# A change to a kernel

A Trainium2 kernel in raw Bass. Each change is traced through the code before it is run; then its result is given, and at the end why.

## The inputs

From the reference program:

~~~python
kernel_name = 'mk_prb_d4_jaxref_r8_f3f353'
~~~

The reference program's inputs, by name, type and shape:

~~~text
L0_attn_x: float32 [4, 256, 512]
L0_attn_wq: float32 [512, 512]
L0_attn_wk: float32 [512, 512]
L0_attn_wv: float32 [512, 512]
L0_attn_wo: float32 [512, 512]
L0_ffn_gate_qweight: int32 [64, 1376]
L0_ffn_gate_scales: float16 [4, 1376]
L0_ffn_gate_zeros: int32 [4, 172]
L0_ffn_up_qweight: int32 [64, 1376]
L0_ffn_up_scales: float16 [4, 1376]
L0_ffn_up_zeros: int32 [4, 172]
L0_ffn_down_qweight: int32 [172, 512]
L0_ffn_down_scales: float16 [11, 512]
L0_ffn_down_zeros: int32 [11, 64]
L1_attn_bv_q: float32 [4, 128]
L1_attn_bv_k: float32 [4, 128]
L1_attn_bv_v: float32 [4, 128]
L1_ffn_W: float32 [512, 512]
L1_ffn_b: float32 [512]
L1_ffn_A: float32 [64, 512]
L1_ffn_B: float32 [512, 64]
L1_ffn_gate_w: float32 [4, 512]
L1_ffn_gate_b: float32 [4]
L2_attn_Wqkv: float32 [6144, 512]
L2_attn_Wo: float32 [512, 4096]
L2_ffn_W_base: float32 [512, 512]
L2_ffn_b_base: float32 [512]
L2_ffn_A_w: float32 [16, 512]
L2_ffn_B_w: float32 [512, 16]
L2_ffn_router_w: float32 [8, 512]
L2_ffn_cores: float32 [8, 16, 16]
L3_attn_Wq: float32 [4096, 512]
L3_attn_bq: float32 [4096]
L3_attn_Wk: float32 [1024, 512]
L3_attn_bk: float32 [1024]
L3_attn_Wv: float32 [1024, 512]
L3_attn_bv: float32 [1024]
L3_attn_Wo: float32 [512, 4096]
L3_attn_M: float32 [8, 128, 128]
L3_attn_z: float32 [8, 128]
L3_ffn_weight_packed: int32 [131072]
L3_ffn_scale: float32 [512, 1]
L3_ffn_zero_point: float32 [512, 1]
L3_ffn_bias: float32 [512]
~~~

## The kernel

This version passes the check below. Parts that the changes do not touch are left out, as marked.

~~~python
def build_program(nc, d, out):
    from contextlib import ExitStack
    import concourse.bass as bass
    from concourse import mybir
    F32, F32R = mybir.dt.float32, mybir.dt.float32r
    BF16, F16, I32 = mybir.dt.bfloat16, mybir.dt.float16, mybir.dt.int32
    ACT, ALU, AXIS = mybir.ActivationFunctionType, mybir.AluOpType, mybir.AxisListType
    P = 128
    C = 512
    KT = C // P
    TOK = 1024
    TT = TOK // P
    SEQ = 256
    NB = TOK // SEQ
    RAW = 5
# ... lines 16 to 19 left out
    NF = 11
    KV2, D2 = 8, 128
    H3 = 8
    R1, E1 = 64, 4
    E2, R2 = 8, 16
    U_W1 = RAW
# ... lines 26 to 30 left out
    with ctx:
# ... lines 32 to 35 left out
        X = keep("X", [P, TT, C])
        XNH = keep("XNH", [P, KT, TOK], F32R)
        XNL = keep("XNL", [P, KT, TOK], F32R)
        raw = keep("raw", [P, RAW, C])
        ident = keep("ident", [P, P])
# ... lines 41 to 49 left out
        PS = ctx.enter_context(nc.psum_tensor("PS", [P, 8, C], F32))
        def phase():
            return ExitStack()
        def f32(ap):
            return ap.bitcast(F32)
        def sb(stack, name, shape, dt=F32):
            return stack.enter_context(nc.sbuf_tensor(name, list(shape), dt))
        LN = {}
        stats = keep("stats", [P, TT, 6])
        ln3_small = {n: keep(f"ln3_{n}", [P, TT, 2] if n == "mv" else [P, TT]) for n in ("mv", "var", "sd", "tmp", "rstd", "half")}
        table = keep("table", [P, 1])
        XNB, TB = 4, 3
        def ln_buffers(stack, l):
            LN[l] = dict(
                mv=sb(stack, f"ln{l}_mv", [P, TT, 2]),
                var=sb(stack, f"ln{l}_var", [P, TT]), sd=sb(stack, f"ln{l}_sd", [P, TT]),
                tmp=sb(stack, f"ln{l}_tmp", [P, TT]), rstd=sb(stack, f"ln{l}_rstd", [P, TT]),
                xn=sb(stack, f"ln{l}_xn", [P, XNB, C]))
        with phase() as early:
# ... lines 69 to 100 left out
            with phase() as mid:
# ... lines 102 to 109 left out
                vrow = sb(mid, "vrow", [P, 4, P])
                inv = sb(mid, "inv", [P, P])
                AG1 = sb(mid, "AG1", [P, KT, R1 + E1])
                BT1 = sb(mid, "BT1", [R1, C])
# ... lines 114 to 148 stand in the diff
            with phase() as st:
# ... lines 150 to 155 stand in the diff
            E_woL = sb(late, "E_woL", [P, 4, C], F32R)
            E_WH = [E_qkvH[:, u, :] for u in range(6)] + [E_woH[:, u, :] for u in range(4)]
            E_WL = [E_qkvL[:, u, :] for u in range(6)] + [E_woL[:, u, :] for u in range(4)]
            with phase() as st:
                with phase() as st2:
                    axr = sb(st2, "axr", [P, TT, R2 + E2])
                    e_m = sb(st2, "e_m", [P, TT])
                    e_p = sb(st2, "e_p", [P, TT, E2])
                    e_s = sb(st2, "e_s", [P, TT])
                    U2 = sb(st2, "U2", [P, TT, E2, R2])
                    UH = sb(st2, "UH", [P, TOK], F32R)
# ... lines 167 to 180 stand in the diff
                E_T = sb(st, "E_T", [P, 5, SEQ])
                E_sw = sb(st, "E_sw", [P, 5, SEQ])
# ... lines 183 to 189 left out
                PL = sb(st, "PL", [P, 3, C], F32R)
# ... lines 191 to 225 left out
        bias_in = sem("bias_in")
        ffn_ps = sem("ffn_ps")
        ffn_x = sem("ffn_x")
        raw_in = [sem(f"raw_in{r}") for r in range(RAW)]
        w_hi = sem("w_hi")
        w_lo = sem("w_lo")
# ... lines 232 to 238 stand in the diff
            eng.wait_ge(ln[name], sum(LN_PARTS[:l]) * PART[name] + n if name in PART else l * TT + n)
        def sems(prefix, names):
            return {n: sem(f"{prefix}_{n}") for n in names.split()}
        a = sems("a", "table init proj t1 t2 q hi lo tp ev vps vcp sc least exp rec pt pe pd pv inv rt r ot wo_ps x")
        def prepared(b, g, ago=0):
            v = g + 5 - ago
            at = b + v // G0
# ... lines 246 to 251 left out
        def quarter(b, g):
            at = {3: 0, 4: 1, 5: 2, 6: 3} if b == NB - 1 else {3: 0, 4: 1, 7: 2}
# ... lines 254 to 267 left out
        f = sems("f", "zin z zout in0 in1 q t w hi lo gu sg a i ih il dps acc x")
        c1 = sems("c", "abs al c v k1 lo_ps gate st sig mask pv xa lat_ps lat_cp")
        d2 = sems("d", "lo_ps c ax g_ps gh gl tp uh ul up x")
        e2 = sems("e", "sm sc least exp rec pn pt phi plo pv ohi olo pq pk sw vt t1 t2 q qhi qlo vtp vhi vlo wo x")
        g3 = sems("g", "in woin s12 s wsh wsl qps m e r sum nps rc mul tp hi lo wo xo out")
        def turns(n, lag):
            return not isinstance(n, int) or 0 <= n - lag < NB * H3
        block = ctx.enter_context(nc.Block())
# ... lines 276 to 282 stand in the diff
            eng.drain().then_inc(phase_done, 1)
            eng.wait_ge(phase_done, passed(n))
        def product3(o, sh, sl, mh, ml, first, last, **shared):
            nc.tensor.matmul(o, sl, mh, start=first, stop=False, **shared)
            nc.tensor.matmul(o, sh, ml, start=False, stop=False, **shared)
            return nc.tensor.matmul(o, sh, mh, start=False, stop=last, **shared)
        @block.sync
        def _(sp):
            def load_x(tiles):
                for tt in tiles:
                    sp.dma_start(X[:, tt, :], d["x"][tt]).then_inc(x_in[tt // 2], 16)
# ... lines 294 to 370 left out
        def _(pool):
            def rest(n, hi, lo, slot):
                pool.wait_ge(w_hi, n + 1)
                nc.gpsimd.tensor_tensor(lo, raw[:, slot, :], f32(hi), ALU.subtract).then_inc(w_lo, 1)
# ... lines 375 to 386 left out
            def rotate(unit):
                U = unit[0]
# ... lines 389 to 392 left out
            def stack_rests(unit):
                U, _, _, _, is_k = unit
                pool.wait_ge(a["hi"], U + 1)
                at = D0 if is_k else 2 * D0
                nc.gpsimd.tensor_tensor(STK[:, :, at:at + D0], A_q[:, :, :], STK[:, :, 0:D0], ALU.subtract).then_inc(a["lo"], 1)
# ... lines 398 to 408 left out
            def scale_tile(n, p):
                for c in range(3):
                    pool.wait_ge(f["t"], n * 3 + (c + 1))
                    if not isinstance(n, int) or n >= 1:
                        pool.wait_ge(f["lo"], n * 3 + (c - 2))
                    nc.gpsimd.tensor_tensor(F_w[:, c, :], F_t[:, c, :], scb[p][:, c, :], ALU.mult).then_inc(f["w"], 1)
            scale_tile(0, 0)
            nc.gpsimd.memset(inv[:, :], 1.0 / P).then_inc(a["init"], 1)
# ... lines 417 to 444 stand in the diff
            roots(2, 1)
            def l2_rest(g, u):
                rest(g * U_L2_G + (U_L2 + u), E_WH[u], E_WL[u], (U_L2 + u) % RAW)
# ... lines 448 to 450 left out
            for tt in range(TT):
                pool.wait_ge(ffn_x, TT + tt + 1)
                nc.gpsimd.tensor_tensor(X[:, tt, :], X[:, tt, :], b2[:, :], ALU.add).then_inc(bias_in, 1)
# ... lines 454 to 472 left out
            def sum_wo(h):
# ... lines 474 to 480 left out
                at = bass.ds(h, 1)
# ... lines 482 to 496 left out
            for tt in range(TT):
                pool.wait_ge(ffn_x, 2 * TT + tt + 1)
                nc.gpsimd.tensor_tensor(X[:, tt, :], X[:, tt, :], b3[:, :], ALU.add).then_inc(bias_in, 1)
# ... lines 500 to 502 left out
        def _(act):
            def copy(o, i, signal=None):
                ins = nc.scalar.activation(o, i, ACT.Copy)
                return ins.then_inc(signal, 1) if signal is not None else ins
            def head(slot, use, hi):
                act.wait_ge(raw_in[slot], use * 16)
                copy(hi, raw[:, slot, :], w_hi)
            def head_of(n, hi):
# ... lines 511 to 530 stand in the diff
                for u in units:
                    if u < RAW:
                        head_of(u, WQH[:, u, :])
                    else:
                        act.wait_ge(w0_in[u - RAW], 16)
                        copy(WQH[:, u, :], parts0[u], w0_hi)
            def roots(part, tiles):
                act.wait_ge(ln["var"], part + 1)
                nc.scalar.activation(LN[0]["sd"][:, tiles], LN[0]["var"][:, tiles], ACT.Sqrt).then_inc(ln["sd"], 1)
            def scale_rows(tt):
                act.wait_ge(nb_in, 1)
                after(act, ln["tp"], tt - XNB + 1)
                nc.scalar.activation(LN[0]["xn"][:, tt % XNB, :], X[:, tt, :], ACT.Identity, scale=LN[0]["rstd"][:, tt:tt + 1],
                                     bias=LN[0]["tmp"][:, tt:tt + 1]).then_inc(ln["xn"], 1)
            def take_rows(tt):
                act.wait_ge(ln["tp"], tt + 1)
                copy(XNH[:, :, tt * P:(tt + 1) * P], PS[:, tt % TB, :].rearrange("p (k t) -> p k t", k=KT), ln["hi"])
            def ffn_heads(n, p, weights):
                for c in weights:
# ... lines 550 to 556 stand in the diff
                copy((kT if is_k else qT)[:, 8 * half:8 * half + 8, tl * P:(tl + 1) * P],
                     PS[:, 6:8, :].rearrange("p e (n t) -> p (e n) t", n=4), a["ev"])
            def take_first(t):
                act.wait_ge(a["pt"], t * 2 - 1)
                after(act, a["pv"], t - 1)
                copy(A_pT[:, 0:4, :], PS[:, 5, :].rearrange("p (h t) -> p h t", h=4), a["pe"])
# ... lines 563 to 566 left out
            def exponentials(t, tb):
# ... lines 568 to 572 left out
                for h in range(4):
                    n, at = order(h), (h // 2) * SEQ
# ... lines 575 to 624 left out
            def ffn_gate(n, p):
                for h in range(2):
                    act.wait_ge(f["gu"], n * 2 + (h + 1))
                    if not isinstance(n, int) or n >= 1:
                        act.wait_ge(f["a"], n * 2 + (h - 1))
                    nc.scalar.activation(F_sg[:, h, :], PS[:, h, :], ACT.Sigmoid).then_inc(f["sg"], 1)
                if not isinstance(n, int) or n >= 2:
                    act.wait_ge(f["dps"], n * 8 - 8)
                for h in range(2):
                    act.wait_ge(f["i"], n * 2 + (h + 1))
                    copy(FIH[p][:, h * C:(h + 1) * C], F_i[:, h, :], f["ih"])
# ... lines 636 to 641 left out
            ffn_gate(0, 0)
            ffn_heads(1, 1, (2,))
            for t, name in [(bv, "bv"), (bvr, "bvr"), (AG1, "ag1"), (BT1, "bt1"), (b1, "b1"), (gb1, "gb1")]:
                act.dma_start(t[tuple(slice(None) for _ in t.shape)], d[name]).then_inc(small_in, 16)
            with act.Fori(0, (NF - 3) // 2) as i:
# ... lines 647 to 659 stand in the diff
                    for n in range(2):
                        act.wait_ge(c1["lat_ps"], n + 1)
                        copy(LAT[:, n * C:(n + 1) * C], PS[0:R1, 6 + n, :], c1["lat_cp"])
                act.wait_ge(c1["st"], b + 1)
                after(act, c1["pv"], 2 * b - 2)
                nc.scalar.activation(A1s[b % 2][:, :], PS[:, s:s + 3, :].rearrange("p n c -> p (n c)"), ACT.Sigmoid,
                                     scale=4.0 * P ** -0.5).then_inc(c1["sig"], 1)
                if b == 1:
                    dense_heads(U_WB2, W2H)
            load_table(ACT.Exp)
            def l2_heads(g, units):
                for u in units:
# ... lines 672 to 681 stand in the diff
                    l2_heads(0, range(tt - 2, tt - 1))
            act.wait_ge(d2["g_ps"], 1)
# ... lines 684 to 686 left out
            for n in range(2):
                act.wait_ge(d2["tp"], n + 1)
                copy(UH[:, n * C:(n + 1) * C], PS[:, n, :], d2["uh"])
            finish(act, 5)
            def take_rows3(tt):
                ln_wait(act, 3, "tp", tt + 1)
                copy(XNH[:, :, tt * P:(tt + 1) * P], PS[:, tt % TB, :].rearrange("p (k t) -> p k t", k=KT), ln["hi"])
            def l2_slot(g, j, step, one, two, first_heads=None, next_heads=None, more_heads=None, between=None):
# ... lines 695 to 701 left out
                if one:
                    for tb in range(2):
# ... lines 704 to 706 left out
                        for h in range(4):
                            at = (h % 2) * SEQ
# ... lines 709 to 786 left out
            def recall(b, heads):
                for h in heads:
# ... lines 789 to 794 left out
                    if turns(n, 2):
                        act.wait_ge(g3["tp"], n - 1)
# ... lines 797 to 802 left out
            finish(act, 8)
        @block.vector
        def _(dve):
# ... lines 806 to 846 stand in the diff
                V.tensor_tensor(X[:, tt, :], X[:, tt, :], PS[:, 4 + tt % 3, :], ALU.add).then_inc(ffn_x, 1)
            def statistics0(tiles):
                for tt in tiles:
                    if tt % 2 == 0:
                        dve.wait_ge(x_in[tt // 2], 32)
                    statistics(0, tt)
            def scales0(part, first, last):
                B, span = LN[0], slice(first, last)
                ln_wait(dve, 0, "stat", last)
                for tt in range(first, last):
                    V.bn_aggr(B["mv"][:, tt, :], stats[:, tt, :]).then_inc(ln["aggr"], 1)
                ln_wait(dve, 0, "aggr", last)
                V.tensor_scalar(B["var"][:, span], B["mv"][:, span, 1], 1e-5, 0.25, ALU.add, ALU.mult).then_inc(ln["var"], 1)
# ... lines 860 to 862 left out
                V.tensor_tensor(B["tmp"][:, span], B["tmp"][:, span], B["var"][:, span], ALU.mult).then_inc(ln["c"], 1)
                ln_wait(dve, 0, "c", part * 4 + 2)
                V.tensor_tensor(B["tmp"][:, span], B["tmp"][:, span], B["sd"][:, span], ALU.add).then_inc(ln["c"], 1)
# ... lines 866 to 868 left out
            def shifts0(first):
                B = LN[0]
                V.scalar_tensor_tensor(B["tmp"][:, first:TT], B["mv"][:, first:TT, 0], -1.0, B["rstd"][:, first:TT], ALU.mult, ALU.mult)\
                 .then_inc(nb_in, 1)
            def scale_rows0(tt):
                B = LN[0]
                V.tensor_scalar(B["xn"][:, tt, :], X[:, tt, :], B["mv"][:, tt, 0:1], B["rstd"][:, tt:tt + 1], ALU.subtract, ALU.mult)\
# ... lines 876 to 896 left out
            def unpack(n, p, weights=(0, 1, 2)):
                dve.wait_ge(f[f"in{p}"], in_count(n, p))
                for c in weights:
# ... lines 900 to 906 left out
                    V.tensor_tensor(F_t[:, c, :], F_q[:, :], zb[p][:, c, :], ALU.subtract).then_inc(f["t"], 1)
# ... lines 908 to 911 left out
                return n * (8 * LOADS) + (8 * LOADS if p else 16 * LOADS)
# ... lines 913 to 919 stand in the diff
                after(dve, a["q"], U)
                ps = PS[:, bank, 0:HALF].rearrange("p (h d) -> p h d", h=H0 // 2)
                half = D0 // 2
                for at in (0, half):
                    ins = V.tensor_tensor(A_sw[:, :, at:at + half], ps[:, :, half - at:D0 - at],
                                          rope0s[:, is_k, tl, at:at + half].unsqueeze(1).broadcast_to([P, H0 // 2, half]), ALU.mult)
                ins.then_inc(a["t2"], 1)
                V.tensor_tensor(A_T1[:, :, :], ps, rope0c[:, is_k, tl, :].unsqueeze(1).broadcast_to([P, H0 // 2, D0]), ALU.mult).then_inc(a["t1"], 1)
            def stack_heads(unit):
# ... lines 929 to 933 left out
                at = 2 * D0 if is_k else D0
                both = STK[:, :, 0:at + D0].rearrange("p h (n d) -> p h n d", d=D0)[:, :, 0:at // D0 + 1:at // D0, :]
                V.tensor_copy(both.bitcast(F32R), A_q[:, :, :].unsqueeze(2).broadcast_to([P, H0 // 2, 2, D0])).then_inc(a["hi"], 1)
# ... lines 937 to 940 left out
            def take_values(unit, n, bank=5, side=1):
                _, b, half, tl, _ = unit
# ... lines 943 to 1041 left out
            count = [0]
            def chain(ins, signal):
                count[0] += 1
                ins.then_inc(signal, 1)
                dve.wait_ge(signal, count[0])
# ... lines 1047 to 1078 left out
                        V.tensor_copy(F_acc[:, tt, :], share).then_inc(f["acc"], 1)
                    else:
                        V.tensor_tensor(F_acc[:, tt, :], F_acc[:, tt, :], share, ALU.add).then_inc(f["acc"], 1)
# ... lines 1082 to 1100 left out
            V.scalar_tensor_tensor(bv_abs[:, :], bv[:, :], -1.0, bv[:, :], ALU.mult, ALU.max).then_inc(c1["abs"], 1)
            value_bindings()
# ... lines 1103 to 1136 stand in the diff
                for tt in range(part * TP, (part + 1) * TP):
                    V.bn_aggr(B["mv"][:, tt, :], stats[:, tt, :]).then_inc(ln["aggr"], 1)
                ln_wait(dve, l, "aggr", (part + 1) * TP)
                V.tensor_scalar(B["var"][:, span], B["mv"][:, span, 1], 1e-5, 0.25, ALU.add, ALU.mult).then_inc(ln["var"], 1)
            def inverses(l, part):
                B, span = ln3_small, slice(part * TP, (part + 1) * TP)
                ln_wait(dve, l, "sd", part + 1)
                V.reciprocal(B["tmp"][:, span], B["sd"][:, span]).then_inc(ln["c"], 1)
                ln_wait(dve, l, "c", part * 4 + 1)
                V.tensor_tensor(B["tmp"][:, span], B["tmp"][:, span], B["var"][:, span], ALU.mult).then_inc(ln["c"], 1)
                ln_wait(dve, l, "c", part * 4 + 2)
                V.tensor_tensor(B["tmp"][:, span], B["tmp"][:, span], B["sd"][:, span], ALU.add).then_inc(ln["c"], 1)
                ln_wait(dve, l, "c", part * 4 + 3)
                V.reciprocal(B["rstd"][:, span], B["tmp"][:, span]).then_inc(ln["c"], 1)
                ln_wait(dve, l, "c", part * 4 + 4)
            def scale_rows(l, xn, tt):
                B = ln3_small
                if tt >= XNB:
                    ln_wait(dve, l, "tp", tt - XNB + 1)
                V.tensor_scalar(xn[:, tt % XNB, :], X[:, tt, :], B["mv"][:, tt, 0:1], B["rstd"][:, tt:tt + 1], ALU.subtract, ALU.mult)\
                 .then_inc(ln["xn"], 1)
            def row_rests(l, tt):
                ln_wait(dve, l, "hi", tt + 1)
# ... lines 1160 to 1165 stand in the diff
                w1 = A1s[b % 2][:, 1024:1536].rearrange("p (h t) -> p h t", h=4)
                seen = mask01[:, :].unsqueeze(1).broadcast_to([P, 4, P])
                V.tensor_tensor(w0, w0, seen, ALU.mult)
                V.tensor_tensor(w1, w1, seen, ALU.mult).then_inc(c1["mask"], 1)
            def add_heads(b, tb):
                tt = 2 * b + tb
                dve.wait_ge(c1["pv"], tt + 1)
                dve.wait_ge(bias_in, tt + 1)
                V.tensor_tensor(X[:, tt, :], X[:, tt, :], PS[:, 6 + tb, :], ALU.add).then_inc(c1["xa"], 1)
# ... lines 1175 to 1260 left out
                    V.tensor_tensor(W3L[:, k, :], t3[k], f32(W3H[:, k, :]), ALU.subtract).then_inc(f["lo"], 1)
            def l2_slot(g, j, step, one, two, final=False, between={}):
                i, q = g * NB + j, 1 - j % 2
                def maxima(tb):
# ... lines 1265 to 1270 left out
                    for h in range(4):
                        at = (h % 2) * SEQ
# ... lines 1273 to 1378 left out
            LAG = 2
# ... lines 1380 to 1389 left out
            def recall(b, heads):
                for h in heads:
# ... lines 1392 to 1398 left out
                        V.tensor_tensor(NL3[h % 2][:, :], PS[:, 4 + h % 2, 0:SEQ], f32(NH3[h % 2][:, :]), ALU.subtract).then_inc(g3["lo"], 1)
# ... lines 1400 to 1414 left out
                    if h == 2 and turns(n, H3):
                        dve.wait_ge(g3["wo"], b * H3)
                        for tl in range(2):
                            xt = X[:, bass.ds(b * 2 + (tl - 2), 1), :].rearrange("p a c -> p (a c)")
                            V.tensor_tensor(xt, xt, PS[:, 6 + tl, :], ALU.add).then_inc(g3["xo"], 1)
# ... lines 1420 to 1422 left out
            recall(NB, range(3))
            finish(dve, 8)
# ... lines 1425 to 1450 stand in the diff
                    pe.wait_ge(ffn_x, n - 2)
                span = slice(tt * P, (tt + 1) * P)
                for k in range(KT):
                    last = product3(PS[:, 4 + tt % 3, :], XNH[:, k, span], XNL[:, k, span], WH[:, k, :], WL[:, k, :], k == 0, k == KT - 1)
                last.then_inc(ffn_ps, 1)
            def rows0(tt):
                ln_wait(pe, 0, "xn", tt + 1)
                if tt >= TB:
                    ln_wait(pe, 0, "lo", tt - TB + 1)
                for k in range(KT):
                    last = nc.tensor.transpose(PS[:, tt % TB, k * P:(k + 1) * P], LN[0]["xn"][:, tt % XNB, k * P:(k + 1) * P], ident[:, :])
                last.then_inc(ln["tp"], 1)
            def dense(o, w, b, half, tl, clear=True):
                for k in range(KT):
                    span, cols = slice(b * SEQ + tl * P, b * SEQ + (tl + 1) * P), slice(half * HALF, (half + 1) * HALF)
                    last = product3(o, XNH[:, k, span], XNL[:, k, span], WQH[:, 4 * w + k, cols], WQL[:, 4 * w + k, cols],
                                    clear and k == 0, k == KT - 1, skip_group_check=True)
                return last
            def project(unit):
                U, b, half, tl, is_k = unit
# ... lines 1471 to 1473 left out
            def first_project(unit):
                U, b, half, tl, is_k = unit
# ... lines 1476 to 1489 left out
            def values(unit):
                U, b, half, tl, _ = unit
                return dense(PS[:, 5, HALF:2 * HALF], 2, b, half, tl, clear=False)
            def transposes(unit):
                U = unit[0]
# ... lines 1495 to 1555 left out
            def scores(t, tb):
# ... lines 1557 to 1567 left out
                for h in range(4):
                    r, n = rows(g, h)
                    at, bank = (h // 2) * SEQ, 2 * tb + h % 2
# ... lines 1571 to 1618 left out
            ln_wait(pe, 0, "lo", TT)
# ... lines 1620 to 1624 left out
            def gate_up(n, p, halves=(0, 1)):
                pe.wait_ge(f["lo"], n * 3 + 2)
                for h in halves:
                    if not isinstance(n, int) or n >= 1:
                        pe.wait_ge(f["i"], n * 2 + (h - 1))
# ... lines 1630 to 1636 stand in the diff
                pe.wait_ge(f["lo"], n * 3 + 3)
                pe.wait_ge(f["il"], n * 2 + 2)
                for tt in range(TT):
                    if not first or tt >= 4:
                        pe.wait_ge(f["acc"], n * 8 + (tt - 3))
# ... lines 1642 to 1648 stand in the diff
                    for n, p in ((NF - 2, 1), (NF - 1, 0)):
                        pe.wait_ge(f["lo"], n * 3 + 3)
                        pe.wait_ge(f["il"], n * 2 + 2)
                        if half == 0 and n == NF - 1:
# ... lines 1653 to 1655 left out
                            mm(PS[:, 0, 0:12], inv[:, :], bv_abs[:, :], start=True, stop=True).then_inc(c1["al"], 1)
                        for tt in range(4 * half, 4 * half + 4):
# ... lines 1658 to 1664 stand in the diff
            probabilities(NB * G0, G0 - 1, None, None)
            pe.wait_ge(a["exp"], 2 * NB * G0)
# ... lines 1667 to 1680 left out
                down(i * 2 + 1, 1)
            gate_up(NF - 2, 1)
# ... lines 1683 to 1692 stand in the diff
                    last = mm(PS[:, 3 + 4 * (tt // 4), at:at + R1 + E1], XT1[:, k, tt * P:(tt + 1) * P], AG1[:, k, :], start=(k == 0),
                              stop=(k == KT - 1), skip_group_check=True)
# ... lines 1695 to 1701 stand in the diff
                    pe.wait_ge(c1["sig"], b - 1)
                elif b == 1:
                    pe.wait_ge(c1["gate"], 1)
                    pe.wait_ge(ffn_x, TT)
# ... lines 1706 to 1732 left out
            ln_wait(pe, 1, "lo", TT)
            l1_scores(0)
            pe.wait_ge(c1["gate"], 9)
            pe.wait_ge(ffn_x, TT)
            for tt in range(TT):
# ... lines 1738 to 1756 stand in the diff
                    pe.wait_ge(small_in, SMALL_L2)
                ln_wait(pe, 2, "hi", tt + 1)
                at = tt * (R2 + E2)
                for k in range(KT):
                    last = mm(PS[:, 3, at:at + R2 + E2], XT2[:, k, tt * P:(tt + 1) * P], AR2[:, k, :], start=(k == 0), stop=(k == KT - 1),
                              skip_group_check=True)
                if tt == TT - 1:
                    last.then_inc(d2["lo_ps"], 1)
            def l2_dense(tt):
# ... lines 1766 to 1768 left out
                ln_wait(pe, 2, "lo", tt + 1)
# ... lines 1770 to 1788 stand in the diff
            for tt in range(4, TT):
                l2_dense(tt)
            pe.wait_ge(d2["c"], 7)
            for tt in range(TT):
                last = nc.tensor.transpose(PS[:, tt // 4, (tt % 4) * P:(tt % 4 + 1) * P],
                                           U2[:, tt, :, :].rearrange("p e r -> p (e r)"), ident[:, :])
                if tt % 4 == 3:
                    last.then_inc(d2["tp"], 1)
            pe.wait_ge(d2["gl"], 1)
            pe.wait_ge(ffn_x, 2 * TT)
# ... lines 1799 to 1805 left out
            def rows3(tt):
# ... lines 1807 to 1814 left out
                for k in range(KT):
                    at = (k // 2) * 2 * P + k % 2
                    last = nc.tensor.transpose(PS[:, tt % TB, k * P:(k + 1) * P], xn3[:, tt % XNB, at:at + 2 * P - 1:2], ident[:, :])
                last.then_inc(ln["tp"], 1)
            def l2_slot(g, j, step, one, two, between=None, behind=None):
# ... lines 1820 to 1844 left out
                if one:
# ... lines 1846 to 1852 left out
                    for h in range(4):
                        at = (h % 2) * SEQ
# ... lines 1855 to 1964 left out
def kernel(**inputs):
# ... lines 1966 to 1970 left out
    P, KT, C, NF = 128, 4, 512, 11
# ... lines 1972 to 1989 left out
    scales = [inner(a[f"L0_ffn_{n}_scales"], 1).reshape(NF, C) for n in ("gate", "up")] + [a["L0_ffn_down_scales"]]
# ... lines 1991 to 2011 left out
    arrays = dict(
# ... lines 2013 to 2026 left out
        ident=np.eye(P, dtype=f32), identb=np.eye(P, dtype=bf16), mask_row=np.concatenate([np.zeros((P, P)), hidden], 1).astype(bf16),
# ... lines 2028 to 2042 left out
~~~

## The check

Each version is built for the chip and then run in the instruction-level simulator with its race detector on. The run must end, and the outputs must be finite and agree with the reference within bounds. A version can fail by a data race, a semaphore race, a deadlock, NaN or inf, wrong values, a read of memory that it has not written, or a refusal by the build. The simulator fills memory that was never written with NaN and refuses most reads of bytes that still belong to an earlier tile.

## Change 1, to the kernel above

~~~diff
--- before.py
+++ after.py
@@ -114,35 +114,43 @@
                 b1 = sb(mid, "b1", [P, C])
                 gb1 = sb(mid, "gb1", [P, E1])
                 with phase() as st:
+                    FD0 = [sb(st, f"FD0{u}", [P, C], F32R) for u in "HL"]
                     F_q = sb(st, "F_q", [P, C], I32)
                     F_t = sb(st, "F_t", [P, 3, C])
                     F_w = sb(st, "F_w", [P, 3, C])
-                    FWH0 = sb(st, "FWH0", [P, 3, C], F32R)
-                    FWL0 = sb(st, "FWL0", [P, 3, C], F32R)
+                    FG0 = [sb(st, f"FG0{u}", [P, 2, C], F32R) for u in "HL"]
                     words = [words0, sb(st, "words1", [P, 3, C], I32)]
                     zb = [zb0, sb(st, "zb1", [P, 3, C], F16)]
                     scb = [scb0, sb(st, "scb1", [P, 3, C], F16)]
-                    FWH = [FWH0, sb(st, "FWH1", [P, 3, C], F32R)]
+                    FG1H = sb(st, "FG1H", [P, 2, C], F32R)
+                    sb(st, "beside_W1L", [P, C])
                     F_acc = sb(st, "F_acc", [P, TT, C])
-                    FWL = [FWL0, sb(st, "FWL1", [P, 3, C], F32R)]
+                    FG1 = [FG1H, sb(st, "FG1L", [P, 2, C], F32R)]
+                    FD1 = [sb(st, f"FD1{u}", [P, C], F32R) for u in "HL"]
                     F_sg = sb(st, "F_sg", [P, 2, C])
                     F_a = sb(st, "F_a", [P, 2, C])
                     F_i = sb(st, "F_i", [P, 2, C])
-                    FIH = [sb(st, f"FIH{p}", [P, TOK], F32R) for p in range(2)]
-                    FIL = [sb(st, f"FIL{p}", [P, TOK], F32R) for p in range(2)]
+                    FIH, FIL = ([], [])
+                    for u in range(2):
+                        FIH.append(sb(st, f"FIH{u}", [P, TOK], F32R))
+                        FIL.append(sb(st, f"FIL{u}", [P, TOK], F32R))
                     F_half = sb(st, "F_half", [P, TT, C], F16)
+                    FWH, FWL = ([[g[u][:, 0, :], g[u][:, 1, :], w[u][:, :]] for g, w in ((FG0, FD0), (FG1, FD1))] for u in range(2))
                 with phase() as st:
+                    sb(st, "beside_FD0", [P, 2 * C])
+                    xn1 = sb(st, "xn1", [P, XNB, C])
                     XT1 = sb(st, "XT1", [P, KT, TOK])
+                    W1H = sb(st, "W1H", [P, KT, C], F32R)
+                    W1L = sb(st, "W1L", [P, KT, C], F32R)
                     K1 = sb(st, "K1", [P, KT, TOK])
                     V1 = sb(st, "V1", [P, TT, C])
                     A1s = [sb(st, f"A1{u}", [P, 1536]) for u in range(2)]
                     LAT = sb(st, "LAT", [R1, TOK])
-                    W1H = sb(st, "W1H", [P, KT, C], F32R)
-                    W1L = sb(st, "W1L", [P, KT, C], F32R)
-                    ln_buffers(st, 1)
                     LA = sb(st, "LA", [P, TT, R1 + E1])
                     g_m = sb(st, "g_m", [P, TT])
                     g_ne = sb(st, "g_ne", [P, TT, E1])
+        with phase() as st:
+            xn2 = sb(st, "xn2", [P, XNB, C])
         with phase() as late:
             WSH = sb(late, "WSH", [P, H3, C], F32R)
             WSL = sb(late, "WSL", [P, H3, C], F32R)
@@ -150,6 +158,10 @@
                 W3H = sb(st, "W3H", [P, KT, C], F32R)
                 W3L = sb(st, "W3L", [P, KT, C], F32R)
                 xn3 = sb(st, "xn3", [P, XNB, C])
+            with phase() as st:
+                sb(st, "below_W1", [P, 6080])
+                W2H = sb(st, "W2H", [P, KT, C], F32R)
+                W2L = sb(st, "W2L", [P, KT, C], F32R)
             E_qkvH = sb(late, "E_qkvH", [P, 6, C], F32R)
             E_qkvL = sb(late, "E_qkvL", [P, 6, C], F32R)
             E_woH = sb(late, "E_woH", [P, 4, C], F32R)
@@ -167,14 +179,11 @@
                     UL = sb(st2, "UL", [P, TOK], F32R)
                     GH = sb(st2, "GH", [P, C], F32R)
                     GL = sb(st2, "GL", [P, C], F32R)
-                    sb(st2, "beside_LAT", [P, 704])
+                    sb(st2, "beside_LAT", [P, 8448])
                     AR2 = sb(st2, "AR2", [P, KT, R2 + E2])
                     coresT = sb(st2, "coresT", [R2, E2 * R2])
                     BwT = sb(st2, "BwT", [R2, C])
                     b2 = sb(st2, "b2", [P, C])
-                    W2H = sb(st2, "W2H", [P, KT, C], F32R)
-                    W2L = sb(st2, "W2L", [P, KT, C], F32R)
-                    xn2 = sb(st2, "xn2", [P, XNB, C])
                     XT2 = sb(st2, "XT2", [P, KT, TOK])
                 wo3 = sb(st, "wo3", [P, 4, C])
                 G_wo = sb(st, "G_wo", [P, C])
@@ -232,7 +241,7 @@
         phase_done = sem("phase_done")
         LN_SIGNALS = dict(stat=TT, aggr=TT, var=1, sd=1, c=4, xn=TT, tp=TT, hi=TT, lo=TT)
         PART = dict(var=1, sd=1, c=4)
-        LN_PARTS = (2, 1, 2, 2)
+        LN_PARTS = (2, 2, 2, 2)
         ln = {n: sem(f"ln_{n}") for n in LN_SIGNALS}
         TP = TT // 2
         def ln_wait(eng, l, name, n):
@@ -276,7 +285,7 @@
         def after(eng, signal, n):
             if not isinstance(n, int) or n > 0:
                 eng.wait_ge(signal, n)
-        BARRIERS = (3, 5, 6, 7, 8)
+        BARRIERS = (5, 6, 7, 8)
         def passed(n):
             return 4 * (BARRIERS.index(n) + 1)
         def finish(eng, n):
@@ -417,28 +426,43 @@
             with pool.Fori(0, (NF - 1) // 2) as i:
                 scale_tile(i * 2 + 1, 1)
                 scale_tile(i * 2 + 2, 0)
-            for tt in range(TT):
+            for u in range(KT):
+                rest(U_W1 + u, W1H[:, u, :], W1L[:, u, :], (U_W1 + u) % RAW)
+            def add_network(tt):
                 pool.wait_ge(f["acc"], (NF - 2) * TT + tt + 1)
                 nc.gpsimd.tensor_tensor(X[:, tt, :], X[:, tt, :], F_half[:, tt, :], ALU.add).then_inc(f["x"], 1)
-            finish(pool, 3)
-            for u in range(KT):
-                rest(U_W1 + u, W1H[:, u, :], W1L[:, u, :], (U_W1 + u) % RAW)
-            for tt in range(TT):
+            def bind_values(tt):
                 ln_wait(pool, 1, "xn", tt + 1)
-                nc.gpsimd.tensor_tensor(V1[:, tt, :], LN[1]["xn"][:, tt % XNB, :], vrow[:, :, :].rearrange("p h e -> p (h e)"), ALU.mult)\
+                nc.gpsimd.tensor_tensor(V1[:, tt, :], xn1[:, tt % XNB, :], vrow[:, :, :].rearrange("p h e -> p (h e)"), ALU.mult)\
                   .then_inc(c1["v"], 1)
+            def bind_keys(tt):
                 ln_wait(pool, 1, "hi", tt + 1)
                 span = slice(tt * P, (tt + 1) * P)
                 nc.gpsimd.tensor_tensor(K1[:, :, span], XT1[:, :, span], qk1[:, :].unsqueeze(2).broadcast_to([P, KT, P]), ALU.mult)\
                   .then_inc(c1["k1"], 1)
-            for tt in range(TT):
-                pool.wait_ge(ffn_x, tt + 1)
-                nc.gpsimd.tensor_tensor(X[:, tt, :], X[:, tt, :], b1[:, :], ALU.add).then_inc(bias_in, 1)
             def roots(l, part):
                 tiles = slice(part * TP, (part + 1) * TP)
                 ln_wait(pool, l, "var", part + 1)
                 nc.gpsimd.tensor_tensor(ln3_small["sd"][:, tiles], ln3_small["var"][:, tiles], ln3_small["half"][:, tiles], ALU.pow)\
                   .then_inc(ln["sd"], 1)
+            for tt in range(TP):
+                add_network(tt)
+            roots(1, 0)
+            for tt in range(TP, TT):
+                add_network(tt)
+            bind_values(0)
+            bind_values(1)
+            roots(1, 1)
+            bind_values(2)
+            bind_values(3)
+            for tt in range(TP):
+                bind_keys(tt)
+            for tt in range(TP, TT):
+                bind_values(tt)
+                bind_keys(tt)
+            for tt in range(TT):
+                pool.wait_ge(ffn_x, tt + 1)
+                nc.gpsimd.tensor_tensor(X[:, tt, :], X[:, tt, :], b1[:, :], ALU.add).then_inc(bias_in, 1)
             for u in range(KT):
                 rest(U_WB2 + u, W2H[:, u, :], W2L[:, u, :], (U_WB2 + u) % RAW)
             roots(2, 0)
@@ -511,20 +535,6 @@
                 head(n % RAW, n // RAW + 1, hi)
             def load_table(function):
                 nc.scalar.activation(table[:, :], table[:, :], function)
-            def normalise(l, XT=None, each=None, first=None, later=None):
-                ln_wait(act, l, "var", 1)
-                nc.scalar.activation(LN[l]["sd"][:, :], LN[l]["var"][:, :], ACT.Sqrt).then_inc(ln["sd"], 1)
-                if first is not None:
-                    first()
-                load_table(later)
-                for tt in range(TT):
-                    ln_wait(act, l, "tp", tt + 1)
-                    bank = PS[:, tt % TB, :].rearrange("p (k t) -> p k t", k=KT)
-                    if XT is not None:
-                        copy(XT[:, :, tt * P:(tt + 1) * P], bank)
-                    copy(XNH[:, :, tt * P:(tt + 1) * P], bank, ln["hi"])
-                    if each is not None:
-                        each(tt)
             for t, name in [(ident, "ident"), (rope0c, "rope0c"), (rope0s, "rope0s")]:
                 act.dma_start(t[tuple(slice(None) for _ in t.shape)], d[name]).then_inc(const_in, 16)
             def split0(units):
@@ -550,7 +560,7 @@
                     if not isinstance(n, int) or n >= 2:
                         act.wait_ge(*((f["dps"], n * 8 - 8) if c == 2 else (f["gu"], n * 2 - 2)))
                     act.wait_ge(f["w"], n * 3 + (c + 1))
-                    copy(FWH[p][:, c, :], F_w[:, c, :], f["hi"])
+                    copy(FWH[p][c], F_w[:, c, :], f["hi"])
             def take_stacks(unit):
                 U, _, half, tl, is_k = unit
                 act.wait_ge(a["tp"], U + 1)
@@ -647,13 +657,18 @@
                 ffn_step(i * 2 + 1, 1)
                 ffn_step(i * 2 + 2, 0)
             ffn_step(NF - 2, 1)
-            ffn_gate(NF - 1, 0)
-            load_table(ACT.Sqrt)
-            finish(act, 3)
             def dense_heads(first, WH):
                 for u in range(KT):
                     head_of(first + u, WH[:, u, :])
-            normalise(1, XT1, first=lambda: dense_heads(U_W1, W1H), later=ACT.Sigmoid)
+            dense_heads(U_W1, W1H)
+            ffn_gate(NF - 1, 0)
+            def take_rows_twice(l, XT, tt):
+                ln_wait(act, l, "tp", tt + 1)
+                bank = PS[:, tt % TB, :].rearrange("p (k t) -> p k t", k=KT)
+                copy(XT[:, :, tt * P:(tt + 1) * P], bank)
+                copy(XNH[:, :, tt * P:(tt + 1) * P], bank, ln["hi"])
+            for tt in range(TT):
+                take_rows_twice(1, XT1, tt)
             for b in range(NB):
                 s = 3 * (b % 2)
                 if b == 1:
@@ -672,10 +687,7 @@
                     n = U_L2 + u
                     head(n % RAW, g * (U_L2_G // RAW) + (n // RAW + 1), E_WH[u])
             for tt in range(TT):
-                ln_wait(act, 2, "tp", tt + 1)
-                bank = PS[:, tt % TB, :].rearrange("p (k t) -> p k t", k=KT)
-                copy(XT2[:, :, tt * P:(tt + 1) * P], bank)
-                copy(XNH[:, :, tt * P:(tt + 1) * P], bank, ln["hi"])
+                take_rows_twice(2, XT2, tt)
                 if tt == 2:
                     act.wait_ge(c1["pv"], TT)
                 if tt >= 2:
@@ -806,41 +818,6 @@
             V = nc.vector
             def statistics(l, tt):
                 V.bn_stats(stats[:, tt, :], X[:, tt, :]).then_inc(ln["stat"], 1)
-            def normalise(l, used=None, between={}):
-                B = LN[l]
-                ln_wait(dve, l, "stat", TT)
-                for tt in range(TT):
-                    V.bn_aggr(B["mv"][:, tt, :], stats[:, tt, :]).then_inc(ln["aggr"], 1)
-                ln_wait(dve, l, "aggr", TT)
-                V.tensor_scalar(B["var"][:, :], B["mv"][:, :, 1], 1e-5, 0.25, ALU.add, ALU.mult).then_inc(ln["var"], 1)
-                ln_wait(dve, l, "sd", 1)
-                V.reciprocal(B["tmp"][:, :], B["sd"][:, :]).then_inc(ln["c"], 1)
-                ln_wait(dve, l, "c", 1)
-                V.tensor_tensor(B["tmp"][:, :], B["tmp"][:, :], B["var"][:, :], ALU.mult).then_inc(ln["c"], 1)
-                ln_wait(dve, l, "c", 2)
-                V.tensor_tensor(B["tmp"][:, :], B["tmp"][:, :], B["sd"][:, :], ALU.add).then_inc(ln["c"], 1)
-                ln_wait(dve, l, "c", 3)
-                V.reciprocal(B["rstd"][:, :], B["tmp"][:, :]).then_inc(ln["c"], 1)
-                ln_wait(dve, l, "c", 4)
-                LAG, DENSE_LAG = 2, 5
-                for tt in range(TT + DENSE_LAG):
-                    if tt < TT:
-                        if tt >= XNB:
-                            ln_wait(dve, l, "tp", tt - XNB + 1)
-                            if used is not None:
-                                dve.wait_ge(used, tt - XNB + 1)
-                        V.tensor_scalar(B["xn"][:, tt % XNB, :], X[:, tt, :], B["mv"][:, tt, 0:1], B["rstd"][:, tt:tt + 1],
-                                        ALU.subtract, ALU.mult).then_inc(ln["xn"], 1)
-                    if LAG <= tt < TT + LAG:
-                        t = tt - LAG
-                        ln_wait(dve, l, "hi", t + 1)
-                        span = slice(t * P, (t + 1) * P)
-                        V.tensor_tensor(XNL[:, :, span], PS[:, t % TB, :].rearrange("p (k t) -> p k t", k=KT),
-                                        f32(XNH[:, :, span]), ALU.subtract).then_inc(ln["lo"], 1)
-                    if tt in between:
-                        between[tt]()
-                    if l >= 1 and tt >= DENSE_LAG:
-                        add_dense(l, tt - DENSE_LAG)
             def add_dense(l, tt):
                 n = (l - 1) * TT + tt
                 dve.wait_ge(ffn_ps, n + 1)
@@ -913,7 +890,7 @@
             def weight_rests(n, p, weights):
                 for c in weights:
                     dve.wait_ge(f["hi"], n * 3 + (c + 1))
-                    V.tensor_tensor(FWL[p][:, c, :], F_w[:, c, :], f32(FWH[p][:, c, :]), ALU.subtract).then_inc(f["lo"], 1)
+                    V.tensor_tensor(FWL[p][c], F_w[:, c, :], f32(FWH[p][c]), ALU.subtract).then_inc(f["lo"], 1)
             def turn_heads(unit, bank=5):
                 U, _, _, tl, is_k = unit
                 dve.wait_ge(a["proj"], U + 1)
@@ -1103,34 +1080,6 @@
             gated(NF - 1, 0)
             gated_rests(NF - 1, 0)
             key_bindings()
-            for tt in range(TT + 2):
-                if tt < TT:
-                    n = (NF - 2) * TT + tt + 1
-                    dve.wait_ge(f["dps"], n)
-                    V.tensor_tensor(F_half[:, tt, :], F_acc[:, tt, :], PS[:, 4 + tt % 4, :], ALU.add).then_inc(f["acc"], 1)
-                if tt >= 2:
-                    dve.wait_ge(f["x"], tt - 1)
-                    statistics(1, tt - 2)
-            finish(dve, 3)
-            normalise(1, c1["v"])
-            dve.wait_ge(c1["lo_ps"], 2)
-            count[0] = 0
-            for n in range(2):
-                last = V.tensor_copy(LA[:, 4 * n:4 * n + 4, :],
-                                     PS[:, 3 + 4 * n, 0:4 * (R1 + E1)].rearrange("p (t r) -> p t r", t=4))
-            chain(last, c1["gate"])
-            gs = LA[:, :, R1:R1 + E1]
-            chain(V.tensor_tensor(gs, gs, gb1[:, :].unsqueeze(1).broadcast_to([P, TT, E1]), ALU.add), c1["gate"])
-            chain(V.tensor_reduce(g_m[:, :], gs, AXIS.X, ALU.max), c1["gate"])
-            chain(V.tensor_tensor(g_ne[:, :, :], gs, g_m[:, :].unsqueeze(2).broadcast_to([P, TT, E1]), ALU.is_lt), c1["gate"])
-            for k in range(3):
-                if k:
-                    chain(V.tensor_tensor(g_ne[:, :, k], g_ne[:, :, k], g_ne[:, :, k - 1], ALU.mult), c1["gate"])
-                r = 8 << k
-                chain(V.tensor_tensor(LA[:, :, r:2 * r], LA[:, :, r:2 * r],
-                                      g_ne[:, :, k].unsqueeze(2).broadcast_to([P, TT, r]), ALU.mult), c1["gate"])
-            gates = count[0]
-            assert gates == 9
             def scales(l, part):
                 B, span = ln3_small, slice(part * TP, (part + 1) * TP)
                 ln_wait(dve, l, "stat", (part + 1) * TP)
@@ -1160,6 +1109,73 @@
                 span = slice(tt * P, (tt + 1) * P)
                 V.tensor_tensor(XNL[:, :, span], PS[:, tt % TB, :].rearrange("p (k t) -> p k t", k=KT), f32(XNH[:, :, span]),
                                 ALU.subtract).then_inc(ln["lo"], 1)
+            def total(tt):
+                dve.wait_ge(f["dps"], (NF - 2) * TT + tt + 1)
+                V.tensor_tensor(F_half[:, tt, :], F_acc[:, tt, :], PS[:, 4 + tt % 4, :], ALU.add).then_inc(f["acc"], 1)
+            def network_statistics(tt):
+                dve.wait_ge(f["x"], tt + 1)
+                statistics(1, tt)
+            for tt in range(TP):
+                total(tt)
+                if tt >= 2:
+                    network_statistics(tt - 2)
+            network_statistics(2)
+            network_statistics(3)
+            scales(1, 0)
+            total(4)
+            inverses(1, 0)
+            scale_rows(1, xn1, 0)
+            scale_rows(1, xn1, 1)
+            total(5)
+            scale_rows(1, xn1, 2)
+            scale_rows(1, xn1, 3)
+            total(6)
+            total(7)
+            row_rests(1, 0)
+            network_statistics(4)
+            row_rests(1, 1)
+            network_statistics(5)
+            row_rests(1, 2)
+            network_statistics(6)
+            network_statistics(7)
+            scales(1, 1)
+            inverses(1, 1)
+            def scale_rows1(tt):
+                dve.wait_ge(c1["v"], tt - XNB + 1)
+                scale_rows(1, xn1, tt)
+            scale_rows1(4)
+            row_rests(1, 3)
+            scale_rows1(5)
+            add_dense(1, 0)
+            scale_rows1(6)
+            row_rests(1, 4)
+            add_dense(1, 1)
+            scale_rows1(7)
+            row_rests(1, 5)
+            add_dense(1, 2)
+            row_rests(1, 6)
+            add_dense(1, 3)
+            row_rests(1, 7)
+            for tt in range(4, TT):
+                add_dense(1, tt)
+            dve.wait_ge(c1["lo_ps"], 2)
+            count[0] = 0
+            for n in range(2):
+                last = V.tensor_copy(LA[:, 4 * n:4 * n + 4, :],
+                                     PS[:, 3 + 4 * n, 0:4 * (R1 + E1)].rearrange("p (t r) -> p t r", t=4))
+            chain(last, c1["gate"])
+            gs = LA[:, :, R1:R1 + E1]
+            chain(V.tensor_tensor(gs, gs, gb1[:, :].unsqueeze(1).broadcast_to([P, TT, E1]), ALU.add), c1["gate"])
+            chain(V.tensor_reduce(g_m[:, :], gs, AXIS.X, ALU.max), c1["gate"])
+            chain(V.tensor_tensor(g_ne[:, :, :], gs, g_m[:, :].unsqueeze(2).broadcast_to([P, TT, E1]), ALU.is_lt), c1["gate"])
+            for k in range(3):
+                if k:
+                    chain(V.tensor_tensor(g_ne[:, :, k], g_ne[:, :, k], g_ne[:, :, k - 1], ALU.mult), c1["gate"])
+                r = 8 << k
+                chain(V.tensor_tensor(LA[:, :, r:2 * r], LA[:, :, r:2 * r],
+                                      g_ne[:, :, k].unsqueeze(2).broadcast_to([P, TT, r]), ALU.mult), c1["gate"])
+            gates = count[0]
+            assert gates == 9
             def causal(b):
                 dve.wait_ge(c1["sig"], b + 1)
                 w0 = A1s[b % 2][:, 0:1024].rearrange("p (h t) -> p h t", h=4)[:, :, 0:P]
@@ -1425,26 +1441,13 @@
         @block.tensor
         def _(pe):
             mm = nc.tensor.matmul
-            def normalise(l, pairs=False, dense=None, ahead=2, early=None):
-                xn = LN[l]["xn"]
-                for tt in range(TT + ahead):
-                    if tt < TT:
-                        ln_wait(pe, l, "xn", tt + 1)
-                        if tt >= TB:
-                            ln_wait(pe, l, "lo", tt - TB + 1)
-                        for k in range(KT):
-                            src = xn[:, tt % XNB, k * P:(k + 1) * P]
-                            if pairs:
-                                at = (k // 2) * 2 * P + k % 2
-                                src = xn[:, tt % XNB, at:at + 2 * P - 1:2]
-                            last = nc.tensor.transpose(PS[:, tt % TB, k * P:(k + 1) * P], src, ident[:, :])
-                        last.then_inc(ln["tp"], 1)
-                    if early is not None and 1 <= tt <= TT:
-                        ln_wait(pe, l, "hi", tt)
-                        early(tt - 1)
-                    if dense is not None and tt >= ahead:
-                        ln_wait(pe, l, "lo", tt - ahead + 1)
-                        dense(tt - ahead)
+            def transpose_rows(l, xn, tt):
+                ln_wait(pe, l, "xn", tt + 1)
+                if tt >= TB:
+                    ln_wait(pe, l, "lo", tt - TB + 1)
+                for k in range(KT):
+                    last = nc.tensor.transpose(PS[:, tt % TB, k * P:(k + 1) * P], xn[:, tt % XNB, k * P:(k + 1) * P], ident[:, :])
+                last.then_inc(ln["tp"], 1)
             def dense_tile(l, tt, WH, WL):
                 n = (l - 1) * TT + tt
                 if tt >= 3:
@@ -1630,7 +1633,7 @@
                     for c in range(2):
                         for k in range(KT):
                             span, half = slice(k * P, (k + 1) * P), slice(h * C, (h + 1) * C)
-                            last = product3(PS[:, 2 * c + h, :], FWH[p][:, c, span], FWL[p][:, c, span], XNH[:, k, half], XNL[:, k, half],
+                            last = product3(PS[:, 2 * c + h, :], FWH[p][c][:, span], FWL[p][c][:, span], XNH[:, k, half], XNL[:, k, half],
                                             k == 0, k == KT - 1)
                     last.then_inc(f["gu"], 1)
             def down(n, p, first=False):
@@ -1642,7 +1645,7 @@
                     elif tt >= 2:
                         pe.wait_ge(a["x"], quarters_before(NB, 0) + tt - 1)
                     span = slice(tt * P, (tt + 1) * P)
-                    product3(PS[:, 4 + tt % 4, :], FIH[p][:, span], FIL[p][:, span], FWH[p][:, 2, :], FWL[p][:, 2, :], True, True)\
+                    product3(PS[:, 4 + tt % 4, :], FIH[p][:, span], FIL[p][:, span], FWH[p][2], FWL[p][2], True, True)\
                         .then_inc(f["dps"], 1)
             def last_downs():
                 for half in range(2):
@@ -1658,7 +1661,7 @@
                             if n == NF - 2:
                                 pe.wait_ge(f["acc"], n * 8 + (tt - 3))
                             span = slice(tt * P, (tt + 1) * P)
-                            last = product3(PS[:, 4 + tt % 4, :], FIH[p][:, span], FIL[p][:, span], FWH[p][:, 2, :], FWL[p][:, 2, :],
+                            last = product3(PS[:, 4 + tt % 4, :], FIH[p][:, span], FIL[p][:, span], FWH[p][2], FWL[p][2],
                                             n == NF - 2, n == NF - 1)
                             if n == NF - 1:
                                 last.then_inc(f["dps"], 1)
@@ -1683,10 +1686,11 @@
             down(NF - 3, 0)
             gate_up(NF - 1, 0)
             last_downs()
-            finish(pe, 3)
             def l1_tile(tt):
                 if tt == 0:
                     pe.wait_ge(w_lo, U_W1 + KT)
+                    pe.wait_ge(f["acc"], (NF - 1) * TT)
+                ln_wait(pe, 1, "lo", tt + 1)
                 dense_tile(1, tt, W1H, W1L)
                 at = (tt % 4) * (R1 + E1)
                 for k in range(KT):
@@ -1695,7 +1699,14 @@
                 if tt % 4 == 3:
                     last.then_inc(c1["lo_ps"], 1)
             pe.wait_ge(small_in, SMALL_L1)
-            normalise(1, dense=l1_tile)
+            for tt in range(TB):
+                transpose_rows(1, xn1, tt)
+            l1_tile(0)
+            for tt in range(TB, TT):
+                transpose_rows(1, xn1, tt)
+                l1_tile(tt - 2)
+            for tt in range(TT - 2, TT):
+                l1_tile(tt)
             def l1_scores(b):
                 s = 3 * (b % 2)
                 if b >= 2:
@@ -1738,19 +1749,12 @@
                 last = nc.tensor.transpose(PS[0:R1, 6 + tt // 4, (tt % 4) * P:(tt % 4 + 1) * P], LA[:, tt, 0:R1], ident[:, :])
                 if tt % 4 == 3:
                     last.then_inc(c1["lat_ps"], 1)
-            def rows2(tt):
-                ln_wait(pe, 2, "xn", tt + 1)
-                if tt >= TB:
-                    ln_wait(pe, 2, "lo", tt - TB + 1)
-                for k in range(KT):
-                    last = nc.tensor.transpose(PS[:, tt % TB, k * P:(k + 1) * P], xn2[:, tt % XNB, k * P:(k + 1) * P], ident[:, :])
-                last.then_inc(ln["tp"], 1)
             for b in range(NB):
                 if b + 1 < NB:
                     l1_scores(b + 1)
                 else:
                     for tt in range(TB):
-                        rows2(tt)
+                        transpose_rows(2, xn2, tt)
                 l1_values(b)
             def l2_route(tt):
                 if tt == 0:
@@ -1770,19 +1774,19 @@
                 dense_tile(2, tt, W2H, W2L)
                 if tt == 0:
                     mm(PS[:, 7, :], coresT[:, :], BwT[:, :], start=True, stop=True).then_inc(d2["g_ps"], 1)
-            rows2(3)
+            transpose_rows(2, xn2, 3)
             for tt in range(3):
                 l2_route(tt)
             l2_dense(0)
-            rows2(4)
+            transpose_rows(2, xn2, 4)
             l2_route(3)
-            rows2(5)
+            transpose_rows(2, xn2, 5)
             l2_dense(1)
             l2_route(4)
-            rows2(6)
+            transpose_rows(2, xn2, 6)
             l2_route(5)
             l2_dense(2)
-            rows2(7)
+            transpose_rows(2, xn2, 7)
             l2_route(6)
             l2_dense(3)
             l2_route(7)
~~~

### Trace

1. Hunks in order.
- SBUF layout: F buffers are split into FG0/FD0/FG1/FD1 and reordered. L1 gets a pad and xn1. xn2 moves to the base, W2H/W2L to a "below_W1" place, and beside_LAT grows.
- LN_PARTS[1] becomes 2 and barrier 3 is dropped.
- Pool: W1 rests precede the F_half adds; roots(1, ·), bind_values and bind_keys are interleaved.
- Act: normalise is removed, dense_heads(U_W1) moves ahead of ffn_gate(NF-1), and take_rows_twice is added.
- DVE: totals, statistics, scaling and dense adds are interleaved. FWL[p][c] indexing changes.
- PE: transpose_rows is added, l1_tile gains waits, and `finish(pe, 3)` is gone.

2. Offsets in the inner phase, in units of C floats.
- F phase: FD0 0-2, F_q 2-3, F_t 3-6, F_w 6-9, FG0 9-13, words1 13-16, zb1 16-17.5, scb1 17.5-19, FG1H 19-21, pad 21-22, F_acc 22-30, FG1L 30-32, FD1 32-34, F_sg 34-36, F_a 36-38, F_i 38-40, FIH0/FIL0 40-44, FIH1/FIL1 44-48, F_half 48-52.
- L1 phase: pad 0-2, xn1 2-6, XT1 6-14, W1H 14-18, W1L 18-22, K1 22-30, V1 30-38, A1s 38-44, LAT 44-46, LA and small tiles 46 to about 47.2.

With no barrier, each overlap needs its own ordering.

3. Does W1H hit live words1/zb1/scb1? Their last use is n=9. `dense_heads(U_W1, W1H)` follows ffn_step(NF-2, 1) on Act. Heads copied for n=10 wait `f["w"], n * 3 + (c + 1)`, at least 31. Pool reaches that only after scale_tile(9), and F_t for n=10 comes after unpack(9) on DVE. The body of ffn_step is left out, but Act's heads for n=10 have no other printed place.

4. Does W1L hit FG1H? Pool's rest waits w_hi, which Act raises after ffn_gate(9), whose `act.wait_ge(f["gu"], n * 2 + (h + 1))` reaches 20. PE has therefore read FG1H. PE's own wait on f["lo"] puts DVE's weight_rests earlier still.

5. xn1 over F_q/F_t: DVE's weight_rests for n=10 waited `f["hi"]` 33, which implies w 33, so Pool has read F_t. XT1 over F_w/FG0/words1: Act waits tp 1, which PE issues after gate_up(10). PE matmuls complete in order, gate_up(10) itself waited on lo 32, and last_downs, before tp 1, on lo 33.

6. K1 over F_acc, where totals are interleaved: acc reaches 9*8 = 72 from the accumulations, then 80 from the eight totals. Pool runs add_network(7), waiting (9)*8+8 = 80, before any bind_values or bind_keys. All F_acc reads are over, and dps 80 means the last downs are over, so FD1 under V1 is dead too. F_sg and F_a precede on DVE.

7. PSUM: transposes use banks 0-2, which gate_up(10) filled. They wait xn 1, issued by DVE after gated(NF-1) and key_bindings. Dense tiles use banks 4-6 and routes 3 and 7; totals read 4-7. `pe.wait_ge(f["acc"], (NF - 1) * TT)` asks 80 before tile 0. That closes it.

8. Deadlock, start. DVE runs totals 0-3 and statistics 0-3, then scales(1,0). Pool adds 0-3 and then roots(1,0). DVE's inverses waits sd for part 1, with total(4) already issued. Pool's add_network(4..7) needs totals 5-7, which DVE issues without waiting on anything further from Pool. Row rests 0-2 need tp 1-3, and transposes 0-2 have no lo wait.

9. Deadlock, middle. Pool does bind_values(0), (1), then roots(1,1), which needs var part 2. DVE gets there after statistics 4-7 and hi 3. scale_rows1(4) needs v 1 and tp 1. row_rests(3) needs tp 4, and PE's transpose 3 needs lo 1 and xn 4. add_dense(1,0) needs l1_tile(0). scale_rows1(6) needs v 3, and Pool's bind_values(2) precedes its keys. scale_rows1(7) needs v 4.

10. Deadlock, end. PE runs transpose 5 (xn 6, lo 3), l1_tile(3) (lo 4, ffn_x 1), transpose 6, l1_tile(4) (ffn_x 2), transpose 7 (lo 5), l1_tile(5) (ffn_x 3). DVE supplies row_rests(4) and add_dense 1 before row_rests(5), add_dense 2 before row_rests(6), and add_dense 3 before row_rests(7). Every wait is met.

11. LN counts: c waits are part*4+1..4, and LN_PARTS[1] = 2 gives totals var 2, sd 2, c 8, matching two calls each of scales, roots and inverses. Offsets for layers 2 and 3 sum LN_PARTS, so they follow. ln3_small is shared by layers 1 and 2; layer 2's rewriting comes after layer 1's reads on DVE, behind its own waits on `c1["gate"]`, and Pool's root reads are followed by DVE's sd waits.

12. Barrier: the four printed finish(·, 3) calls are removed. A use of passed(3) in left-out Sync lines cannot be seen and is not assumed.

13. W2 placement. In late, WSH and WSL take 8192 floats; below_W1 adds 6080, so W2H begins at 14272 and W2L ends at 18464 if read as 14272 + 4192. Correction in the next step.

14. Each W2 tile is 2048 floats, so W2H is 14272-16320 and W2L 16320-18368. E_qkvH is 8192-11264 and E_qkvL 11264-14336. The last 64 columns of E_qkvL[:, 5, :] thus lie on W2H[:, 0, 0:64]. E_woH and E_woL lie on W2 as well.

15. When are those written? Act's `l2_heads(0, range(tt - 2, tt - 1))` covers units 0-5, written to E_qkvH only, clear of W2. The rest for unit 5 is Pool's l2_rest. If issued as soon as w_hi allows, it could run while l2_dense(4..7) still reads W2H. The Pool lines calling it (448-450 or 454-472) are left out. If the call follows the bias loop, its `pool.wait_ge(ffn_x, TT + tt + 1)` up to 16 closes the overlap. Undecided.

16. beside_LAT: st2 begins at 18432, nine tiles reach 22800, and +8448 gives 31248. LAT through g_ne must end at or below that; the start of mid's inner phase rests on left-out sizes. If W1H equals W2H's address, the phase starts at 7104 and g_ne ends at 31240, which fits. The pads look consistent. W2 then sits exactly on W1, which is dead when dense_heads(U_WB2) runs at b == 1: gate and ffn_x TT were waited by PE, whose lat transposes and later scores Act depends on.

17. xn2 at the base lies on early tiles, whose lines are left out. WSH, written for layer 3, shares it.

18. Weighing: the printed synchronisation that replaces barrier 3 holds throughout. The riskiest new access in the printed path is K1 over F_acc, closed by Pool's acc wait of 80. The one open place is E_qkvL[5] against W2H, a possible data race that unseen lines decide. The forecast is a pass, with a data race as the main alternative.

Verdict before the run: it passes the check (chance of passing: 62 in 100).

### Result

The version failed with a data race.

~~~text
RaceCondition: Single-core race (core 0)
WRITE(E_qkvL) without proper synchronization with prior op READ(W2H) which is PE instruction #3139, but this WRITE is only synchronized with PE instructions through #3118.
Prior Instruction I-9115 :  PE Matmult wait:S[ffn_x]>=10 out=[dt.float32@PS_set+2560:[[4096, 128], [1, 512]]] in=[dt.float32r@W2H_set:[[2048, 128], [1, 512]], dt.float32r@XNL_set+512:[[4096, 128], [1, 128]]] start_tensor_calc=True stop_tensor_calc=False tile_size=(128, 128) tile_position=(0, 0) 
Current Instruction I-736 :  PL TensorTensor wait:S[w_hi]>=19 out=[dt.float32r@E_qkvL_set+2560:[[3072, 128], [1, 512]]] in=[dt.float32@raw_set+1536:[[2560, 128], [1, 512]], dt.float32@E_qkvH_set+2560:[[3072, 128], [1, 512]]] op=AluOpType.subtract  update:S[w_lo]++1
~~~

## Trying a fix

Steps 14 and 15 found this place and left it open. Pool's `w_hi` wait of 19 orders the write of `E_qkvL[:, 5, :]` only through PE #3118; PE #3139, the reader of `W2H[:, 0, :]`, waits `ffn_x` 10. `below_W1` at 6080 makes the 64-column overlap; 6144 removes it.

~~~diff
--- before.py
+++ after.py
@@ -160,5 +160,5 @@
                 xn3 = sb(st, "xn3", [P, XNB, C])
             with phase() as st:
-                sb(st, "below_W1", [P, 6080])
+                sb(st, "below_W1", [P, 6144])
                 W2H = sb(st, "W2H", [P, KT, C], F32R)
                 W2L = sb(st, "W2L", [P, KT, C], F32R)
~~~

W2H now starts at 14336, where E_qkvL ends, and W2L ends at 18432, where st2 begins. By step 16's base, W2L's last 64 columns meet K1's first 64, tokens of batch 0. Act's `c1["st"]` wait of 2 before `dense_heads(U_WB2, W2H)` likely puts their last read earlier. The main risk is E_woH and E_woL, which still share W2's place; their heads likely follow barrier 5. A pass is favoured. Chance of passing: 85 in 100.

The patched version passed the check.

The run confirms that `W2H` clear of `E_qkvL` ends the race; the patched version was not run on a chip. The patch cures the fault and adds no wait, so Pool's early rest stays. It gives up only the exact fit of W2 on W1 by step 16's base. Step 16's base, that `c1["st"]` covers K1's reads and that the `E_woH` heads follow barrier 5 are all guesses at left-out lines. A Pool wait before unit 5's rest could also mend it.

## Why change 1 failed

The rule is the Trainium skill's architecture page's: engines run in parallel and only semaphores order them. Act copies unit 5's head right after `take_rows_twice(2, XT2, 7)`, so its count follows PE only up to `transpose_rows(2, xn2, 7)`; `l2_dense(4)` comes later. Before the change, `W2H` lay in `st2`, disjoint from `E_qkvL`. A chip could read low parts as `W2H` values (not run).

The trace in hindsight. Step 14 found the very overlap, and step 15 named the right pair, unit 5's rest against `l2_dense(4..7)`. Step 18 then kept it only as "the main alternative". An overlap that no printed line closed was treated as probably safe, on the supposition that the call might follow the bias loop.

No printed line supported that supposition: `rest` itself waits only `w_hi`. Step 15 also omitted `l2_dense(3)`, which PE's list likewise places after `transpose_rows(2, xn2, 7)`, from the exposed reads.

Step 14's other overlap, `E_woH` and `E_woL` on W2, was never traced; the patched version still has it, so its order must come from elsewhere. Step 13's end of `W2L` was wrong and step 14 corrected it.

To carry over. When a tile is re-placed by a pad of hand-counted size, add up the start and end of every tile sharing those bytes; for any overlap, partial or whole, find the wait, the chain of waits or the explicit drain that puts the new writer behind the last access to the old tile. Where none is found, count that place as the likely failure.
